# A change to a kernel

A Trainium2 kernel in raw Bass. Each change is traced through the code before it is run; then its result is given, and at the end why.

## The inputs

From the reference program:

~~~python
kernel_name = 'mk_flamingo_gated_d2_seqx_r4_4ac92a'
~~~

The reference program's inputs, by name, type and shape:

~~~text
x: float32 [8, 256, 256]
ctx_1024: float32 [8, 120, 256]
mask_Bx1xS2_bk0: bool [8, 1, 120]
mask_SxS2_fk0: float32 [256, 120]
mask_BxS2_bf0: bool [8, 120]
g_xattn: float32 [2]
g_ffn: float32 [2]
L0_xattn_Wq: float32 [256, 256]
L0_xattn_bq: float32 [256]
L0_xattn_Wk: float32 [256, 256]
L0_xattn_bk: float32 [256]
L0_xattn_Wv: float32 [256, 256]
L0_xattn_bv: float32 [256]
L0_xattn_Wo: float32 [256, 256]
L0_xattn_bo: float32 [256]
L0_ffn_Wq: float32 [16, 64, 256]
L0_ffn_Wk: float32 [16, 64, 256]
L0_ffn_Wv: float32 [8, 64, 256]
L0_ffn_Ws: float32 [16, 8, 256]
L0_ffn_Wd: float32 [16, 8, 256]
L0_ffn_Wo: float32 [8, 256, 64]
L1_xattn_W_q: float32 [256, 256]
L1_xattn_b_q: float32 [256]
L1_xattn_W_k: float32 [256, 256]
L1_xattn_b_k: float32 [256]
L1_xattn_W_v: float32 [256, 256]
L1_xattn_b_v: float32 [256]
L1_xattn_W_o: float32 [256, 256]
L1_xattn_b_o: float32 [256]
L1_ffn_Wg: float32 [256, 12]
L1_ffn_Wup: float32 [12, 256, 1024]
L1_ffn_bup: float32 [12, 1024]
L1_ffn_Wdown: float32 [12, 1024, 256]
L1_ffn_bdown: float32 [12, 256]
~~~

## The kernel

This version passes the check below. Parts that the changes do not touch are left out, as marked.

~~~python
from contextlib import ExitStack
import numpy as np
import concourse.bass as bass
from concourse import mybir
from concourse.alu_op_type import AluOpType as ALU
ACT = mybir.ActivationFunctionType
AX_X = mybir.AxisListType.X
F32 = mybir.dt.float32
F16 = mybir.dt.float16
BF16 = mybir.dt.bfloat16
I32 = mybir.dt.int32
U8 = mybir.dt.uint8
P = 128
SPLIT = 64.0
UNSPLIT = 1.0 / SPLIT ** 2
# ... lines 16 to 21 left out
B, SQ, D = 8, 256, 256
SK = 120
H = 16
DK = D // H
DH = 64
E0 = 8
E1, TOP1, HID = 12, 3, 1024
TILES = B * SQ // P
TPB = SQ // P
C = D // P
class Chain:
    def __init__(self, eng, sem, per=0, turn=0):
        self.eng, self.sem, self.base, self.per, self.n = eng, sem, turn * per, per, 0
# ... lines 35 to 37 left out
    def __call__(self, instruction):
        self.count(instruction)
        self.eng.wait_ge(self.sem, self.base + self.n)
# ... lines 41 to 44 left out
def bcast_mid(ap, n):
    return ap.unsqueeze(1).to_broadcast([ap.shape[0], n, ap.shape[1]])
def matmul3(pe, out, terms):
    last = None
# ... lines 49 to 51 left out
        last = pe.matmul(out, lhs[1], rhs[0], start=False, stop=(n == len(terms) - 1))
# ... lines 53 to 76 left out
SETUP_BANKS = 4
STRAIGHT_AFTER = 11
def setup_stage(nc, a, s):
    with ExitStack() as ctx:
        sb = lambda name, shape, dt=F32: ctx.enter_context(nc.sbuf_tensor(name, shape, dt))
        sem = lambda name: ctx.enter_context(nc.semaphore(name))
# ... lines 83 to 88 left out
        rows = sb("bias_rows", [8, P])
# ... lines 90 to 92 left out
        ps = ctx.enter_context(nc.psum_tensor("setup_psum", [P, SETUP_BANKS + 1, 512], F32))
        x_loaded = [sem(f"x_loaded{i}") for i in range(2)]
# ... lines 95 to 120 left out
        def _(sp):
            x = a["x"].rearrange("b (t p) d -> p (b t) d", p=P)
            n = TILES // 2
            for i in range(2):
                sp.dma_start(s.x[:, n * i:n * i + n, :], x[:, n * i:n * i + n, :]).then_inc(x_loaded[i], 16)
# ... lines 126 to 130 left out
        def _(act):
# ... lines 132 to 140 left out
            for g, (_, dst, _) in enumerate(groups):
                act.wait_ge(transposed, g + 1)
                act.activation(flat(dst[0]), ps[:, g % SETUP_BANKS, :], ACT.Copy, scale=SPLIT).then_inc(hi_made, 1)
                if g == STRAIGHT_AFTER:
                    act.wait_ge(w_loaded[6], 64)
                    for n in range(4):
                        act.activation(s.w0[n][:, 0], raw0[n][:], ACT.Copy, scale=SPLIT).then_inc(act_step, 1)
                    act.wait_ge(w_loaded[7], 16)
                    act.activation(s.wg[:, 0], rawwg[:], ACT.Copy, scale=SPLIT).then_inc(act_step, 1)
# ... lines 150 to 152 left out
        def _(pool):
            chain = Chain(pool, pool_step)
            chain(pool.memset(s.ident[:], 0.0))
            pool.affine_select(out=s.ident[:], in_=s.ident[:], compare_op=ALU.not_equal, fill=1.0, base=0,
                               pattern=[[-1, P]], channel_multiplier=1).then_inc(ident_made, 1)
# ... lines 158 to 164 left out
            for n, k in enumerate(("L0_xattn_bq", "L0_xattn_bk", "L1_xattn_b_q", "L1_xattn_b_k")):
                pool.dma_start(rows[2 * n:2 * n + 2, :], b2(k)).then_inc(small_loaded, 16)
# ... lines 167 to 174 left out
            pool.dma_start(s.bdown[:], a["L1_ffn_bdown"]).then_inc(small_loaded, 16)
            pool.dma_start(s.causal[:], a["mask_SxS2_fk0"].rearrange("(t p) k -> p t k", p=P)).then_inc(small_loaded, 16)
        @block.tensor
        def _(pe):
# ... lines 179 to 188 left out
            pe.transpose(ps[:, SETUP_BANKS, 8:8 + E1 * 8], rowsu[:], s.ident[0:E1 * 8, 0:E1 * 8]).then_inc(transposed, 1)
        @block.vector
        def _(dve):
# ... lines 192 to 194 left out
            for g, (_, dst, _) in enumerate(groups):
                if g < TILES:
                    if g % (TILES // 2) == 0:
                        dve.wait_ge(x_loaded[g // (TILES // 2)], 16)
# ... lines 199 to 222 left out
            for n in range(3):
                limb = bf16_part(left)
                left -= limb
                chain(dve.tensor_scalar(s.limb[:, n:n + 1], s.row_f[:], float(n), limb, ALU.is_equal, ALU.mult))
            chain(dve.tensor_reduce(s.first[:], s.limb[:], AX_X, ALU.add))
            dve.tensor_copy(s.mask_w[:, 1], s.first[:].to_broadcast([P, P]))
            dve.tensor_copy(s.ident_b[:], s.ident[:])
# ... lines 230 to 233 left out
            dve.tensor_scalar(s.tgu[:], s.tg[:], UNSPLIT, None, ALU.mult)
# ... lines 235 to 239 left out
def run_slots(eng, slot, drains):
    slot(0, 0, 0)
    slot(1, 0, 1)
    with eng.Fori(1, B // 2 - 1) as i:
        slot(2 * i, i, 0)
        slot(2 * i + 1, i, 1)
    slot(B - 2, B // 2 - 1, 0)
    slot(B - 1, B // 2 - 1, 1)
    for k in range(drains):
        slot(B + k, B // 2 + k // 2, k % 2)
# ... lines 250 to 262 left out
def xattn_stage(nc, a, s, layer):
    t = f"x{layer}_"
    w = (s.w0, s.w1)[layer]
    with ExitStack() as ctx:
        sb = lambda name, shape, dt=F32: ctx.enter_context(nc.sbuf_tensor(t + name, shape, dt))
        sem = lambda name: ctx.enter_context(nc.semaphore(t + name))
        two = lambda name, shape, dt=F32: [sb(f"{name}{i}", shape, dt) for i in range(2)]
        c_in = two("ctx", [SK, D])
        m_in = two("mask", [P, SK], U8)
        xn = two("xn", [P, TPB, D])
        xt = two("xt", [P, 2, C, SQ], F16)
        ct = two("ct", [P, 2, C, SK], F16)
        qf, kf = two("qf", [P, C, SQ]), two("kf", [P, C, SK])
        qt = two("qt", [P, 2, C, SQ], F16)
        ks = two("ks", [P, 2, C, SK], F16)
        km = two("km", [P, 2, C, 2, SK], F16)
        vf = two("vf", [SK, D])
        va = two("va", [SK, 2, H, DK + 1], F16)
        mb = two("mb", [P, SK], BF16)
        keep = two("keep", [P, SK])
        live = two("live", [P, 1])
        mx = two("mx", [P, HG])
        pr = two("pr", [P, HG, SK])
        pt = two("pt", [SK, 2, HG, P], F16)
# ... lines 287 to 289 left out
        zeros = sb("zeros", [P, WIDE])
        ps = ctx.enter_context(nc.psum_tensor(t + "ps", [P, 8, 512], F32))
        front, back = ps[:, 0, :], ps[:, 1, :]
        S = lambda u: ps[:, 2 + u % 2, 0:HG * SK].rearrange("p (h k) -> p h k", h=HG)
        PT = lambda u: ps[0:SK, 4 + u % 2, :].rearrange("p (h q) -> p h q", h=HG)
        O = lambda ti: ps[:, 6 + ti, 0:H * (DK + 1)].rearrange("p (h d) -> p h d", h=H)
# ... lines 296 to 315 left out
        rows_zeroed = sem("rows_zeroed") if layer == 1 else None
        step = sem("step")
        block = ctx.enter_context(nc.Block())
# ... lines 319 to 326 left out
        def _(sp):
            masks = (a["mask_Bx1xS2_bk0"].rearrange("b o k -> b (o k)"), a["mask_BxS2_bf0"])[layer]
            for b in range(B):
                if b >= 2:
                    sp.wait_ge(load_free, b - 1)
                sp.dma_start(c_in[b % 2][:], a["ctx_1024"][b]).then_inc(loaded[b % 2], 16)
# ... lines 333 to 339 stand in the diff
            chain = Chain(pool, ones_set)
            for par in range(2):
                chain(pool.memset(va[par][:, 0, :, DK:DK + 1], 1.0))
                chain(pool.memset(va[par][:, 1, :, DK:DK + 1], 0.0))
            chain(pool.memset(zeros[:], 0.0))
            chain(pool.memset(zeros[:, D:D + 1].bitcast(I32), TOKENS))
        @block.scalar
        def _(act):
            def evacuate(b, j):
                par = b % 2
                act.wait_ge(front_ready, XA_FRONT * b + j + 1)
                if j == XN_T:
                    ins = act.activation(xt[par][:, 0].rearrange("p c q -> p (c q)"), front, ACT.Copy, scale=SPLIT)
                elif j == CTX_T:
                    ins = act.activation(ct[par][:, 0].rearrange("p c k -> p (c k)"), front[:, 0:C * SK], ACT.Copy, scale=SPLIT)
                elif j == Q_T:
                    for to in (qf[par], qt[par][:, 0]):
                        for m in range(C):
                            ins = act.activation(to[:, m, :], front[:, m * SQ:(m + 1) * SQ], ACT.Identity,
                                                 bias=s.bqk[:, 4 * layer + m:4 * layer + m + 1], scale=UNSPLIT)
                else:
                    for m in range(C):
                        ins = act.activation(kf[par][:, m, :], front[:, m * SK:(m + 1) * SK], ACT.Identity,
                                             bias=s.bqk[:, 4 * layer + 2 + m:4 * layer + 3 + m], scale=UNSPLIT / DK ** 0.5)
                ins.then_inc(act_front, 1)
            def spread_keys(b):
                par = b % 2
                act.wait_ge(front_done, XA_FRONT_CREDIT + XA_FRONT * b + K_T + 1)
                for i in range(2):
                    ins = act.activation(km[par][:].rearrange("p l m h k -> p (l m) h k")[:, :, i, :],
                                         ks[par][:].rearrange("p l m k -> p (l m) k"), ACT.Copy, scale=s.odd_of[:, i:i + 1])
                ins.then_inc(km_ready, 1)
            def exps(b, u):
# ... lines 373 to 376 left out
                for h in range(HG):
                    ins = act.activation(pr[u % 2][:, h, :], S(u)[:, h, :], ACT.Exp, bias=mx[u % 2][:, h:h + 1])
                ins.then_inc(p_ready, 1)
            def pt_part(b, u):
# ... lines 381 to 384 left out
                act.activation(pt[u % 2][:, 0], PT(u), ACT.Copy, scale=SPLIT).then_inc(pt_hi, 1)
            def back_hi(b, ti):
                act.wait_ge(back_ready, BACK * b + 2 * ti + 1)
                act.activation(cnt[:, ti, 0], back[:, 0:D].rearrange("p (c q) -> p c q", c=C),
                               ACT.Copy).then_inc(act_back, 1)
# ... lines 390 to 407 left out
        def _(pe):
            pair = lambda ap, c, lo, n: tuple(ap[:, hl, c, lo:lo + n] for hl in range(2))
            def project(b, j):
                par = b % 2
                pe.wait_ge(front_done, XA_FRONT * b + j + 1)
                if j == XN_T:
                    pe.wait_ge(xn_ready, b + 1)
                    for c in range(C):
                        for ti in range(TPB):
                            last = pe.transpose(front[:, c * SQ + ti * P:c * SQ + (ti + 1) * P],
                                                xn[par][:, ti, c * P:(c + 1) * P], s.ident[:])
                elif j == CTX_T:
                    pe.wait_ge(loaded[par], 32 * (b // 2 + 1))
                    for c in range(C):
                        last = pe.transpose(front[:, c * SK:(c + 1) * SK], c_in[par][:, c * P:(c + 1) * P],
                                            s.ident[0:SK, 0:SK])
                elif j == V_:
                    last = matmul3(pe, front[0:SK, 0:D], [(pair(ct[par], c, 0, SK), pair(w[2], c, 0, D)) for c in range(C)])
                else:
                    wj, src, n = (w[0], xt[par], SQ) if j == Q_T else (w[1], ct[par], SK)
# ... lines 428 to 431 left out
            def score(b, u):
# ... lines 433 to 439 left out
                rows = slice(ROWS32 * r, ROWS32 * r + ROWS32)
                first = True
                if layer == 1:
                    for limb in range(3):
                        pe.matmul(S(u), s.ident_b[:], bcast_mid(s.causal_b[:, ti, limb, :], HG), start=first, stop=False)
                        first = False
                pe.matmul(S(u), s.mask_w[rows, layer, :], bcast_mid(mb[par][rows, :], HG), start=first, stop=False)
                for m in range(C):
                    for n, (ql, kl) in enumerate(((0, 0), (0, 1), (1, 0))):
                        last = pe.matmul(S(u)[:, 2 * m:2 * m + 2, :], qt[par][rows, ql, m, ti * P:ti * P + P],
# ... lines 450 to 512 left out
        def _(dve):
# ... lines 514 to 517 left out
            def normalised_x(b):
                for ti in range(TPB):
                    tile = TPB * b + ti
                    ins = dve.tensor_scalar(xn[b % 2][:, ti, :], s.x[:, tile, :], s.mv[:, tile, 0:1], s.rstd[:, tile:tile + 1],
                                            ALU.subtract, ALU.mult)
                ins.then_inc(xn_ready, 1)
# ... lines 524 to 587 left out
            def update(b, ti):
                j, tile = BACK * b + 2 * ti + 1, TPB * b + ti
                dve.wait_ge(back_ready, j + 1)
                dve.scalar_tensor_tensor(s.x[:, tile, :], back[:, 0:D], s.tgu[:, layer:layer + 1], s.x[:, tile, :],
                                         ALU.mult, ALU.add).then_inc(back_done, 1)
# ... lines 593 to 657 left out
SPREAD = 4
# ... lines 659 to 661 left out
def ffn_stage(nc, a, s):
# ... lines 663 to 668 left out
    with ExitStack() as ctx:
        sb = lambda name, shape, dt=F32: ctx.enter_context(nc.sbuf_tensor(t + name, shape, dt))
        sem = lambda name: ctx.enter_context(nc.semaphore(t + name))
        two = lambda name, shape, dt=F32: [sb(f"{name}{i}", shape, dt) for i in range(2)]
        xn = sb("xn", [P, TPB, D])
        xt = two("xt", [P, 2, C, SQ], F16)
# ... lines 675 to 701 left out
        ps = ctx.enter_context(nc.psum_tensor(t + "ps", [P, 8, 512], F32))
        bank = lambda use: ps[:, USE[use] % 2, :]
        S = lambda h: ps[:, 2 + h % 2, :].rearrange("p (t k) -> p t k", t=TPB)
# ... lines 705 to 736 left out
        def parts_of(use):
# ... lines 738 to 744 left out
            rows = v_row[:, SPREAD * r:SPREAD * r + SPREAD].rearrange("p g x c -> p (g x) c")
            return rows[:, :, 0:DH], rows[:, :, VW:VW + DH], 1.0 / SPLIT
        @block.sync
        def _(sp):
# ... lines 749 to 811 left out
            def slot(b, half, par):
                if b >= 1:
                    mask_back(b - 1, 1 - par)
                if b < B - 1:
                    values_out(b + 1)
                if b >= 1:
                    for ti in range(TPB):
                        heads_out(b - 1, ti)
                if b < B - 1:
                    values_back(b + 1)
                if b >= 1:
                    for ti in range(TPB):
                        heads_back(b - 1, ti)
                if b < B - 1:
                    mixes_out(b + 1, 1 - par)
                    mixes_back(b + 1)
                    for ti in range(TPB):
                        head_values(b + 1, 1 - par, ti)
# ... lines 830 to 832 left out
        def _(pool):
# ... lines 834 to 842 left out
            def rows(b):
# ... lines 844 to 858 left out
        def _(act):
# ... lines 860 to 866 left out
            def high(b, j):
# ... lines 868 to 871 left out
                if what == F_XN:
                    ins = act.activation(xt[b % 2][:, 0].rearrange("p c q -> p (c q)"), front, ACT.Copy, scale=SPLIT)
                elif what == F_GATES:
                    act.activation(g[:].rearrange("p a e -> p (a e)"), front, ACT.Copy, scale=UNSPLIT)
                    act.activation(mix[:], front.rearrange("p (t v h e) -> p t v h e", t=TPB, v=2, h=H)[:, :, 0],
                                   ACT.Exp, scale=-UNSPLIT).then_inc(act_high, 1)
                    return
                else:
# ... lines 880 to 884 left out
                    ins = act.activation(to, front.rearrange("p (a c) -> p a c", a=to.shape[1]), ACT.Copy, scale=scale)
                ins.then_inc(act_high, 1)
            def exps(b, h):
# ... lines 888 to 891 left out
                for ti in range(TPB):
                    ins = act.activation(pr[h % 2][:, ti, :], S(h)[:, ti, :], ACT.Exp, bias=nb[h % 2][:, ti:ti + 1])
                ins.then_inc(p_ready, 1)
            def heads_hi(b, ti):
# ... lines 896 to 898 left out
                act.activation(at_row[:, ti, :, 0:DH], at[:, ti].rearrange("p h x d -> p (h x) d"), ACT.Copy).then_inc(at_hi, 1)
            def back_hi(b, ti):
                use = b, (F_Z, ti)
                act.wait_ge(front_ready, USE[use] + 1)
                act.activation(zt[:, 0].rearrange("p c q -> p (c q)"), bank(use), ACT.Copy).then_inc(act_high, 1)
# ... lines 904 to 920 left out
        def _(pe):
            pair = lambda ap, c, lo, n: tuple(ap[:, hl, c, lo:lo + n] for hl in range(2))
            def score(b, h):
# ... lines 924 to 928 left out
                rows = slice(DH * (h % 2), DH * (h % 2) + DH)
# ... lines 930 to 1050 left out
        def _(dve):
# ... lines 1052 to 1090 left out
            def normalised_x(b):
                for ti in range(TPB):
                    tile = TPB * b + ti
                    ins = dve.tensor_scalar(xn[:, ti, :], s.x[:, tile, :], s.mv[:, tile, 0:1], s.rstd[:, tile:tile + 1],
                                            ALU.subtract, ALU.mult)
                ins.then_inc(xn_ready, 1)
# ... lines 1097 to 1146 left out
            def update(b, ti):
                use, tile = (b, (F_OUT, ti)), TPB * b + ti
                dve.wait_ge(front_ready, USE[use] + 1)
                dve.scalar_tensor_tensor(s.x[:, tile, :], bank(use)[:, 0:D], s.tgu[:, 2:3], s.x[:, tile, :],
                                         ALU.mult, ALU.add).then_inc(out_done, 1)
# ... lines 1152 to 1206 left out
BT = TPB * P
NB = (TOP1 * TILES * P + E1 * (BT - 1)) // BT
CHOICES = TOP1 * TILES
UP_PAIRS = M // 2
LAST_TURN = (NB - 4) // 2
# ... lines 1212 to 1225 stand in the diff
    with eng.Fori(1, LAST_TURN) as i:
        slot(2 * i + 1, 1, i)
        slot(2 * i + 2, 0, i + 1)
    for j in range(2 * LAST_TURN + 1, NB):
        slot(j, j % 2, j // 2)
def moe_stage(nc, a, s, out):
    t = "m_"
    rows_in = s.rows_in
    with ExitStack() as ctx:
        sb = lambda name, shape, dt=F32: ctx.enter_context(nc.sbuf_tensor(t + name, shape, dt))
# ... lines 1236 to 1255 stand in the diff
        self.uraw, self.draw, self.us, self.dsp, self.bue = uraw, draw, us, dsp, bue
        self.u_loaded = [sem(f"u_loaded{i}") for i in range(2)]
        self.d_loaded = [sem(f"d_loaded{i}") for i in range(2)]
        self.up_hi, self.up_split = sem("up_hi"), sem("up_split")
        self.down_hi, self.down_split = sem("down_hi"), sem("down_split")
        self.u_ready, self.y_ready = sem("u_ready"), sem("y_ready")
    def load_up(self, sp, j, par, turn=0, first=False):
        e = sp.value_load(self.expert_of[0:1, bass.ds(j, 1)], min_val=0, max_val=E1 - 1)
        if not first:
            sp.wait_ge(self.up_split, j + 1)
        sp.dma_start(self.uraw[par][:],
                     self.a["L1_ffn_Wup"][bass.ds(e, 1)].rearrange("o (c p) h -> (o p) c h", p=P)).then_inc(self.u_loaded[par], 16)
    def load_down(self, sp, j, par, turn=0, first=False):
        e = sp.value_load(self.expert_of[0:1, bass.ds(j, 1)], min_val=0, max_val=E1 - 1)
        if not first:
            sp.wait_ge(self.down_split, j + 1)
        sp.dma_start(self.draw[par][:],
                     self.a["L1_ffn_Wdown"][bass.ds(e, 1)].rearrange("o (m p) d -> (o p) m d", p=P)).then_inc(self.d_loaded[par], 16)
    def split_up_hi(self, act, j, par, turn, first=False):
        act.wait_ge(self.u_loaded[par], 16 * (turn + 1))
        if not first:
            act.wait_ge(self.u_ready, UP_PAIRS * (j + 1))
        act.activation(self.us[par][:, 0], self.uraw[par][:], ACT.Copy, scale=SPLIT).then_inc(self.up_hi, 1)
    def split_down_hi(self, act, j, par, turn, first=False):
        act.wait_ge(self.d_loaded[par], 16 * (turn + 1))
        if not first:
            act.wait_ge(self.y_ready, TPB * (j + 1))
        act.activation(self.dsp[par][:, 0], self.draw[par][:], ACT.Copy, scale=SPLIT).then_inc(self.down_hi, 1)
    def split_up_lo(self, dve, j, par, turn=0):
        e = dve.value_load(self.expert_of[0:1, bass.ds(j, 1)], min_val=0, max_val=E1 - 1)
        dve.tensor_copy(self.bue[par][:].unsqueeze(1), self.s.bup[:, bass.ds(e, 1), :])
        dve.wait_ge(self.up_hi, j + 1)
        dve.scalar_tensor_tensor(self.us[par][:, 1], self.uraw[par][:], SPLIT, self.us[par][:, 0],
                                 ALU.mult, ALU.subtract).then_inc(self.up_split, 1)
    def split_down_lo(self, dve, j, par, turn=0):
# ... lines 1291 to 1297 stand in the diff
        sem("cw_exp"), sem("cwt_ready"), sem("cwt_done"), sem("b_ready"), sem("b_done"))
    dve_step = sem("dve_step")
    cw_ready, shifted = sem("cw_ready"), sem("shifted")
# ... lines 1301 to 1309 stand in the diff
        token = sb("token", [P, TILES], I32)
        g, work, hit = (sb(n, [P, TILES, E1]) for n in ("g", "work", "hit"))
        chosen = sb("chosen", [P, TOP1, TILES, E1])
        picked = sb("picked", [P, TOP1, TILES, E1])
        sel, cw = sb("sel", [P, TILES, E1]), sb("cw", [P, TILES, E1])
        cw_out = xn[:, :, D + 1:D + META]
        sel16 = sb("sel16", [P, TILES, E1], F16)
        before, ones = sb("before", [P, P], F16), sb("ones", [P, P], F16)
        place = sb("place", [P, TILES, E1])
# ... lines 1319 to 1325 stand in the diff
        tr = lambda k: ps[:, k % 2, :]
# ... lines 1327 to 1332 stand in the diff
            chain = Chain(pool, masks_made)
            pool.memset(ones[:], 1.0)
            chain(pool.memset(before[:], 1.0))
            pool.iota(nth[:], [[1, NB]], base=0, channel_multiplier=0)
            pool.memset(xn[:, :, D + META:WIDE], 0.0)
# ... lines 1338 to 1351 stand in the diff
            for j in range(2):
                weights.load_down(sp, j, j, first=True)
            sp.wait_ge(b_done, TILES)
            sp.dma_start(out.rearrange("b (t p) d -> p (b t) d", p=P), s.x[:]).then_inc(out_based, 16)
            sp.wait_ge(out_based, 16)
        @block.scalar
        def _(act):
            for k in range(B):
                act.wait_ge(tr_ready, k + 1)
                if k >= 2:
                    act.wait_ge(gate_done, k - 1)
                act.activation(xt[k % 2][:, 0], tr(k).rearrange("p (c q) -> p c q", c=C),
                               ACT.Copy, scale=SPLIT).then_inc(tr_hi, 1)
            act.wait_ge(shifted, 1)
# ... lines 1366 to 1372 stand in the diff
        @block.tensor
        def _(pe):
            def gate(k):
                pe.wait_ge(tr_done, k + 1)
                for ti in range(TPB):
                    last = matmul3(pe, G[:, TPB * k + ti, :],
                                   [(tuple(xt[k % 2][:, hl, c, ti * P:(ti + 1) * P] for hl in range(2)),
                                     tuple(s.wg[:, hl, c, :] for hl in range(2))) for c in range(C)])
                last.then_inc(gate_done, 1)
            for k in range(B):
# ... lines 1383 to 1385 left out
                for c in range(C):
                    for ti in range(TPB):
                        last = pe.transpose(tr(k)[:, c * SQ + ti * P:c * SQ + (ti + 1) * P],
                                            xn[:, TPB * k + ti, c * P:(c + 1) * P], s.ident[:])
                last.then_inc(tr_ready, 1)
                if k >= 1:
                    gate(k - 1)
            gate(B - 1)
            pe.wait_ge(masks_made, 2)
            pe.wait_ge(sel_ready, 1)
            pe.matmul(RANK, before[:], sel16[:], start=True, stop=False)
            for tile in range(TILES - 1):
                pe.matmul(RANK[:, tile + 1:, :], ones[:], bcast_mid(sel16[:, tile, :], TILES - 1 - tile),
                          start=False, stop=(tile == TILES - 2))
            for tile in range(TILES):
# ... lines 1401 to 1417 stand in the diff
            dve.scalar_tensor_tensor(xt[k % 2][:, 1], tr(k).rearrange("p (c q) -> p c q", c=C),
                                     SPLIT, xt[k % 2][:, 0], ALU.mult, ALU.subtract).then_inc(tr_done, 1)
        @block.vector
        def _(dve):
            chain = Chain(dve, dve_step)
            dve.sem_inc(weights.up_split, 2)
            dve.sem_inc(weights.down_split, 2)
            for k in range(B):
                for ti in range(TPB):
                    tile = TPB * k + ti
                    ins = dve.tensor_scalar(xn[:, tile, 0:D], s.x[:, tile, :], s.mv[:, tile, 0:1],
                                            s.rstd[:, tile:tile + 1], ALU.subtract, ALU.mult)
                ins.then_inc(xn_ready, 1)
# ... lines 1431 to 1434 left out
            chain(dve.tensor_scalar(g[:], G, UNSPLIT, None, ALU.mult))
            src = g[:]
            for r in range(TOP1):
                most = top[:, min(r, 1), :]
                chain(dve.tensor_reduce(most, src, AX_X, ALU.max))
                chain(dve.tensor_tensor(hit[:], src, bcast(most, E1), ALU.is_equal))
                chain(dve.tensor_tensor(hit[:], hit[:], bcast_mid(s.rank[:], TILES), ALU.mult))
                chain(dve.tensor_reduce(top[:, 2, :], hit[:], AX_X, ALU.max))
                chain(dve.tensor_tensor(chosen[:, r], hit[:], bcast(top[:, 2, :], E1), ALU.is_equal))
                if r < TOP1 - 1:
                    chain(dve.scalar_tensor_tensor(work[:], chosen[:, r], MASKED, src, ALU.mult, ALU.add))
                    src = work[:]
            chain(dve.tensor_tensor(sel[:], chosen[:, 0], chosen[:, 1], ALU.add))
# ... lines 1448 to 1454 stand in the diff
            chain(dve.tensor_tensor(cw[:], work[:], sel[:], ALU.mult))
            chain(dve.tensor_reduce(top[:, 1, :], cw[:], AX_X, ALU.add))
            chain(dve.reciprocal(top[:, 2, :], top[:, 1, :]))
            chain(dve.tensor_scalar(top[:, 2, :], top[:, 2, :], s.tg[:, 3:4], None, ALU.mult))
            dve.tensor_tensor(cw_out, cw[:], bcast(top[:, 2, :], E1), ALU.mult).then_inc(cw_ready, 1)
            dve.wait_ge(counted, 1)
            chain(dve.tensor_scalar(filled[:], TOTAL, float(BT - 1), None, ALU.add))
            chain(dve.tensor_scalar(filled[:], filled[:], BT.bit_length() - 1, None, ALU.logical_shift_right))
            chain(dve.tensor_copy(blocks[:], filled[:]))
            chain(dve.tensor_copy(ends[:, 0:1], blocks[:, 0:1]))
            for e in range(1, E1):
                chain(dve.tensor_tensor(ends[:, e:e + 1], ends[:, e - 1:e], blocks[:, e:e + 1], ALU.add))
            chain(dve.tensor_tensor(start[:], ends[:], blocks[:], ALU.subtract))
            chain(dve.scalar_tensor_tensor(place[:], bcast_mid(start[:], TILES), float(BT), RANK, ALU.mult, ALU.add))
# ... lines 1469 to 1495 stand in the diff
    xt_hi, xt_split = sem("xt_hi"), sem("xt_split")
    u_ready = sem("u_ready")
    h_gelu = sem("h_gelu")
    h_hi, h_done = sem("h_hi"), sem("h_done")
    y_ready = sem("y_ready")
    y_done = sem("y_done")
    block = ctx.enter_context(nc.Block())
    U = lambda q: ps[:, q, :].rearrange("p (m k) -> p m k", m=2)
    T = ps[:, UP_PAIRS, :]
    Y = lambda ti: ps[:, UP_PAIRS + 1 + ti, 0:D]
    def ahead(j, par, turn, n, do):
        if not isinstance(j, int) or j + n < NB:
            do(j + n, (par + n) % 2, turn + (par + n) // 2)
    @block.sync
# ... lines 1510 to 1530 stand in the diff
    def _(pool):
# ... lines 1532 to 1542 stand in the diff
            pool.wait_ge(y_added[par], 32 * ((NB + 1 - par) // 2))
    @block.scalar
    def _(act):
        act.sem_inc(h_gelu, UP_PAIRS)
        up_part = lambda j, par, turn: weights.split_up_hi(act, j, par, turn)
        down_part = lambda j, par, turn: weights.split_down_hi(act, j, par, turn)
        def rows_part(j, par, turn):
            act.wait_ge(turned, 2 + j + 1)
            act.activation(xt[par][:, 0].rearrange("p c q -> p (c q)"), T, ACT.Copy, scale=SPLIT).then_inc(xt_hi, 1)
        def gelus(j, par, turn):
            for q in range(UP_PAIRS):
                act.wait_ge(u_ready, UP_PAIRS * (j + 2) + q + 1)
                act.wait_ge(h_done, UP_PAIRS * j + q + 1)
                for m in range(2):
                    ins = act.activation(hf[:, q, m, :], U(q)[:, m, :], ACT.Gelu, bias=weights.bue[par][:, 2 * q + m:2 * q + m + 1],
                                         scale=UNSPLIT)
                ins.then_inc(h_gelu, 1)
# ... lines 1560 to 1562 left out
        def slot(j, par, turn):
            ahead(j, par, turn, 2, up_part)
            ahead(j, par, turn, 1, gelus)
            ahead(j, par, turn, 2, rows_part)
            ahead(j, par, turn, 1, down_part)
        run_blocks(act, slot)
    @block.tensor
    def _(pe):
        pe.sem_inc(u_ready, 2 * UP_PAIRS)
# ... lines 1572 to 1583 stand in the diff
            pe.wait_ge(xt_split, 1 + j + 1)
            for q in range(UP_PAIRS):
                pe.wait_ge(h_gelu, UP_PAIRS * j + q + 1)
                for m in (2 * q, 2 * q + 1):
                    last = matmul3(pe, U(q)[:, m % 2, :],
                                   [(tuple(weights.us[par][:, hl, k, m * P:(m + 1) * P] for hl in range(2)),
                                     tuple(xt[par][:, hl, k, :] for hl in range(2))) for k in range(C)])
                last.then_inc(u_ready, 1)
        def down(j, par, turn):
            pe.wait_ge(h_done, UP_PAIRS * (j + 2))
            pe.wait_ge(down_split, 2 + j + 1)
            for ti in range(TPB):
                pe.wait_ge(y_done, TPB * j + ti + 1)
                matmul3(pe, Y(ti),
                        [(tuple(hs[par][:, hl, m, ti * P:(ti + 1) * P] for hl in range(2)),
                          tuple(weights.dsp[par][:, hl, m, :] for hl in range(2))) for m in range(M)]).then_inc(y_ready, 1)
        turn_rows(0, 0, 0)
        turn_rows(1, 1, 0)
        up(0, 0, 0)
        def slot(j, par, turn):
# ... lines 1604 to 1610 stand in the diff
        dve.sem_inc(h_done, UP_PAIRS)
        dve.sem_inc(y_done, TPB)
        up_part = lambda j, par, turn: weights.split_up_lo(dve, j, par)
        down_part = lambda j, par, turn: weights.split_down_lo(dve, j, par)
        def rows_part(j, par, turn):
            dve.wait_ge(xt_hi, j + 1)
            dve.scalar_tensor_tensor(xt[par][:, 1].rearrange("p c q -> p (c q)"), T, SPLIT,
                                     xt[par][:, 0].rearrange("p c q -> p (c q)"),
                                     ALU.mult, ALU.subtract).then_inc(xt_split, 1)
        def hidden(j, par, turn):
            for q in range(UP_PAIRS):
                n = UP_PAIRS * j + q
                dve.wait_ge(h_gelu, UP_PAIRS + n + 1)
                if q == 0:
                    dve.wait_ge(y_ready, TPB * (j + 1))
                dve.tensor_scalar(hs[par][:, 0, 2 * q:2 * q + 2, :], hf[:, q], SPLIT, None, ALU.mult).then_inc(h_hi, 1)
                dve.wait_ge(h_hi, n + 1)
                dve.scalar_tensor_tensor(hs[par][:, 1, 2 * q:2 * q + 2, :], hf[:, q], SPLIT, hs[par][:, 0, 2 * q:2 * q + 2, :],
# ... lines 1629 to 1644 stand in the diff
            ahead(j, j % 2, j // 2, 2, up_part)
            ahead(j, j % 2, j // 2, 1, hidden)
            ahead(j, j % 2, j // 2, 2, rows_part)
            ahead(j, j % 2, j // 2, 1, down_part)
        output(NB - 1)
OUTPUTS = {"out": ((B, SQ, D), F32)}
def build(nc, a, out):
    s = Store()
    with ExitStack() as ctx:
        sb = lambda name, shape, dt=F32: ctx.enter_context(nc.sbuf_tensor(name, shape, dt))
        s.x = sb("x", [P, TILES, D])
# ... lines 1656 to 1661 left out
        s.wg = sb("wg", [P, 2, C, E1], F16)
        s.ident = sb("ident", [P, P])
        s.head_of = sb("head_of", [P, 8])
        s.odd_of = sb("odd_of", [P, 2])
        s.row, s.row_f, s.first, s.limb = sb("row", [P, 1], I32), sb("row_f", [P, 1]), sb("first", [P, 1]), sb("limb", [P, 3])
        s.e16 = sb("e16", [P, P], F16)
        s.mask_w = sb("mask_w", [P, 2, P], BF16)
        s.ident_b = sb("ident_b", [P, P], BF16)
        s.causal_b = sb("causal_b", [P, TPB, 3, SK], BF16)
# ... lines 1671 to 1677 stand in the diff
        s.bdown = sb("bdown", [E1, D])
        s.causal = sb("causal", [P, TPB, SK])
        s.tg, s.tgu = sb("tg", [P, 4]), sb("tgu", [P, 4])
        s.mv, s.mvs, s.bn = sb("mv", [P, TILES, 2]), sb("mvs", [P, 2]), sb("bn", [P, 6])
        s.xs = sb("xs", [P, D])
        s.var, s.nt, s.rstd = sb("var", [P, TILES]), sb("nt", [P, TILES]), sb("rstd", [P, TILES])
# ... lines 1684 to 1693 left out
def store_stage(nc, a, s, out):
    with ExitStack() as ctx:
        done = ctx.enter_context(nc.semaphore("out_stored"))
        block = ctx.enter_context(nc.Block())
# ... lines 1698 to 1708 left out
def kernel(**inputs):
# ... lines 1710 to 1715 left out
    for name in _INS:
        v = _np.ascontiguousarray(inputs[name])
        arrays[f"in_{name}"] = v
        drams[name] = nc.dram_tensor(f"in_{name}", v.shape, _mybir.dt.from_np(v.dtype), kind="ExternalInput").ap()
    out = nc.dram_tensor("out_0", (B, SQ, D), F32, kind="ExternalOutput").ap()
# ... lines 1721 to 1723 left out
~~~

## The check

Each version is built for the chip and then run in the instruction-level simulator with its race detector on. The run must end, and the outputs must be finite and agree with the reference within bounds. A version can fail by a data race, a semaphore race, a deadlock, NaN or inf, wrong values, a read of memory that it has not written, or a refusal by the build. The simulator fills memory that was never written with NaN and refuses most reads of bytes that still belong to an earlier tile.

## Change 1, to the kernel above

~~~diff
--- before.py
+++ after.py
@@ -333,7 +333,7 @@
                 sp.dma_start(m_in[b % 2][:], masks[b:b + 1, :].partition_broadcast(P)).then_inc(loaded[b % 2], 16)
             if layer == 1:
                 sp.wait_ge(ones_set, 6)
-                sp.dma_start(s.rows_in.rearrange("(n p) d -> p n d", p=P), bcast_mid(zeros[:], NB * TPB)).then_inc(rows_zeroed, 16)
+                sp.dma_start(s.rows_in[0:1, :], zeros[0:1, :]).then_inc(rows_zeroed, 16)
                 sp.wait_ge(rows_zeroed, 16)
         @block.gpsimd
         def _(pool):
@@ -1212,14 +1212,18 @@
 TOKENS = TILES * P
 META = 1 + E1
 WIDE = 272
-RING = 8
+RING = 6
+AHEAD = 3
+COLUMNS = NB * TPB
+HOT_GROUP = 8
 ROUTE_SEMS = ("xn_ready", "tr_ready", "tr_hi", "tr_done", "gate_done", "cw_exp", "cwt_ready",
               "cwt_done", "b_ready", "b_done", "dve_step", "cw_ready", "shifted", "masks_made",
-              "sel_ready", "counted", "slots_ready", "experts_ready", "sent", "out_based")
+              "sel_ready", "counted", "experts_ready", "hot_ready", "map_ready", "map_done",
+              "table_written", "out_based")
 EXPERT_SEMS = ("up_hi", "up_split", "down_hi", "down_split", "turned", "xt_hi", "xt_split", "u_ready",
                "h_gelu", "h_hi", "h_done", "y_ready", "y_done")
-LOAD_SEMS = (*(f"{n}{i}" for n in ("u_loaded", "d_loaded", "x_loaded", "y_added") for i in range(2)),
-             *(f"meta_loaded{i}" for i in range(RING)))
+LOAD_SEMS = (*(f"{n}{i}" for n in ("u_loaded", "d_loaded", "y_added") for i in range(2)),
+             *(f"x_loaded{i}" for i in range(RING)))
 def run_blocks(eng, slot):
     for j in range(3):
         slot(j, j % 2, j // 2)
@@ -1236,20 +1240,25 @@
         sems = {name: ctx.enter_context(nc.semaphore(t + name))
                 for name in (*ROUTE_SEMS, *EXPERT_SEMS, *LOAD_SEMS)}
         sem = lambda name: sems[name]
-        slot_of = sb("slot_of", [P, CHOICES], I32)
+        row_of = sb("row_of", [P, COLUMNS], I32)
         expert_of = sb("expert_of", [1, NB], I32)
         with ExitStack() as work:
             buf = lambda name, shape, dt=F32: work.enter_context(nc.sbuf_tensor(t + name, shape, dt))
             two = lambda name, shape, dt=F32: [buf(f"{name}{i}", shape, dt) for i in range(2)]
             uraw, draw = two("uraw", [P, C, HID]), two("draw", [P, M, D])
             us, dsp = two("us", [P, 2, C, HID], F16), two("ds", [P, 2, M, D], F16)
-            xg = two("xg", [P, TPB, D])
+            xg = [buf(f"xg{i}", [P, TPB, WIDE]) for i in range(RING)]
             xt = two("xt", [P, 2, C, BT], F16)
             ps = work.enter_context(nc.psum_tensor(t + "ps", [P, 8, 512], F32))
             bue = two("bue", [P, M])
             weights = ExpertWeights(a, s, sem, uraw, draw, us, dsp, bue, expert_of)
-            route(nc, s, t, sem, ps, xt, rows_in, slot_of, expert_of, weights, out)
-            run_experts(nc, s, t, sem, work, ps, xg, xt, rows_in, out, weights)
+            route(nc, s, t, sem, ps, xt, xg, rows_in, row_of, expert_of, weights, out)
+            run_experts(nc, s, t, sem, work, ps, xg, xt, rows_in, row_of, out, weights)
+def gather_rows(pool, j, sem, xg, rows_in, row_of):
+    for ti in range(TPB):
+        column = j * TPB + ti
+        pool.indirect_dma_start(xg[j % RING][:, ti, :], None, rows_in[:, :],
+                                bass.IndirectOffsetOnAxis(row_of[:, column:column + 1], 0)).then_inc(sem(f"x_loaded{j % RING}"), 16)
 class ExpertWeights:
     def __init__(self, a, s, sem, uraw, draw, us, dsp, bue, expert_of):
         self.a, self.s, self.expert_of = a, s, expert_of
@@ -1291,7 +1300,7 @@
         dve.wait_ge(self.down_hi, j + 1)
         dve.scalar_tensor_tensor(self.dsp[par][:, 1], self.draw[par][:], SPLIT, self.dsp[par][:, 0],
                                  ALU.mult, ALU.subtract).then_inc(self.down_split, 1)
-def route(nc, s, t, sem, ps, xt, rows_in, slot_of, expert_of, weights, out):
+def route(nc, s, t, sem, ps, xt, xg, rows_in, row_of, expert_of, weights, out):
     xn_ready, tr_ready, tr_hi, tr_done = sem("xn_ready"), sem("tr_ready"), sem("tr_hi"), sem("tr_done")
     gate_done = sem("gate_done")
     cw_exp, cwt_ready, cwt_done, b_ready, b_done = (
@@ -1301,9 +1310,9 @@
     masks_made = sem("masks_made")
     sel_ready = sem("sel_ready")
     counted = sem("counted")
-    slots_ready = sem("slots_ready")
     experts_ready = sem("experts_ready")
-    sent, out_based = sem("sent"), sem("out_based")
+    hot_ready, map_ready, map_done = sem("hot_ready"), sem("map_ready"), sem("map_done")
+    table_written, out_based = sem("table_written"), sem("out_based")
     with ExitStack() as prep:
         sb = lambda name, shape, dt=F32: prep.enter_context(nc.sbuf_tensor(t + name, shape, dt))
         xn = sb("xn", [P, TILES, WIDE])
@@ -1319,7 +1328,14 @@
         top = sb("top", [P, 3, TILES])
         filled, blocks, ends = sb("filled", [P, E1], I32), sb("blocks", [P, E1]), sb("ends", [P, E1])
         start = sb("start", [P, E1])
-        slot_f = sb("slot_f", [P, CHOICES])
+        slot_f, slot_i = sb("slot_f", [P, CHOICES]), sb("slot_i", [P, CHOICES], I32)
+        lane_i, column_i = sb("lane_i", [P, CHOICES], I32), sb("column_i", [P, CHOICES], I32)
+        lane_f, column_f = sb("lane_f", [P, CHOICES]), sb("column_f", [P, CHOICES])
+        lanes_i, lanes = sb("lanes_i", [P, P], I32), sb("lanes", [P, P], F16)
+        row_i, row_f = sb("row_i", [P, TILES], I32), sb("row_f", [P, TILES])
+        lane_hot = sb("lane_hot", [P, CHOICES, P], F16)
+        column_hot = weights.dsp[1][:].rearrange("p l m d -> p (l m d)")[:, 0:CHOICES * COLUMNS].rearrange(
+            "p (n k) -> p n k", n=CHOICES)
         nth, nth_f = sb("nth", [1, NB], I32), sb("nth_f", [1, NB])
         past, expert_f = sb("past", [1, NB, E1]), sb("expert_f", [1, NB])
         cwt = sb("cwt", [E1, TILES * P])
@@ -1327,6 +1343,9 @@
         G = ps[:, 2, 0:TILES * E1].rearrange("p (t e) -> p t e", t=TILES)
         RANK = ps[:, 3, 0:TILES * E1].rearrange("p (t e) -> p t e", t=TILES)
         TOTAL = ps[:, 4, 0:E1]
+        CW_T = lambda q: ps[0:E1, 5 + q % 2, :]
+        MAP = ps[:, 7, 0:COLUMNS]
+        BASE = lambda tile: ps[:, tile % 2, 0:D]
         block = prep.enter_context(nc.Block())
         @block.gpsimd
         def _(pool):
@@ -1338,14 +1357,18 @@
             pool.iota(token[:], [[P, TILES]], base=0, channel_multiplier=1)
             pool.affine_select(out=before[:], in_=before[:], compare_op=ALU.is_ge, fill=0.0, base=-1,
                                pattern=[[1, P]], channel_multiplier=-1).then_inc(masks_made, 1)
-            pool.wait_ge(slots_ready, 1)
-            pool.wait_ge(cw_ready, 1)
-            for n in range(CHOICES):
-                pool.indirect_dma_start(rows_in[:, :], bass.IndirectOffsetOnAxis(slot_of[:, n:n + 1], 0),
-                                        xn[:, n % TILES, :], None).then_inc(sent, 16)
-            pool.wait_ge(sent, 16 * CHOICES)
+            pool.iota(row_i[:], [[P, TILES]], base=1, channel_multiplier=1)
+            chain(pool.iota(lanes_i[:], [[1, P]], base=0, channel_multiplier=0))
+            pool.tensor_copy(row_f[:], row_i[:])
+            chain(pool.tensor_copy(lanes[:], lanes_i[:]))
+            pool.wait_ge(table_written, 16)
+            pool.wait_ge(map_done, 1)
+            for j in range(AHEAD):
+                gather_rows(pool, j, sem, xg, rows_in, row_of)
         @block.sync
         def _(sp):
+            sp.wait_ge(cw_ready, 1)
+            sp.dma_start(rows_in[1:1 + TOKENS, :].rearrange("(t p) d -> p t d", p=P), xn[:]).then_inc(table_written, 16)
             sp.wait_ge(experts_ready, 1)
             for j in range(2):
                 weights.load_up(sp, j, j, first=True)
@@ -1366,7 +1389,7 @@
             act.activation(work[:], work[:], ACT.Exp).then_inc(cw_exp, 1)
             for q in range(TILES // 4):
                 act.wait_ge(cwt_ready, q + 1)
-                act.activation(cwt[:, q * 512:(q + 1) * 512], ps[0:E1, 4 + q, :], ACT.Copy).then_inc(cwt_done, 1)
+                act.activation(cwt[:, q * 512:(q + 1) * 512], CW_T(q), ACT.Copy).then_inc(cwt_done, 1)
             weights.split_up_hi(act, 0, 0, 0, first=True)
             weights.split_up_hi(act, 1, 1, 0, first=True)
             weights.split_down_hi(act, 0, 0, 0, first=True)
@@ -1401,17 +1424,23 @@
                 last = pe.matmul(TOTAL, ones[:], sel16[:, tile, :], start=(tile == 0), stop=(tile == TILES - 1))
             last.then_inc(counted, 1)
             pe.wait_ge(cw_ready, 1)
-            pe.wait_ge(slots_ready, 1)
             for q in range(TILES // 4):
+                if q >= 2:
+                    pe.wait_ge(cwt_done, q - 1)
                 for ti in range(4):
-                    last = pe.transpose(ps[0:E1, 4 + q, ti * P:(ti + 1) * P], cw_out[:, 4 * q + ti, :], s.ident[:])
+                    last = pe.transpose(CW_T(q)[:, ti * P:(ti + 1) * P], cw_out[:, 4 * q + ti, :], s.ident[:])
                 last.then_inc(cwt_ready, 1)
+            for n in range(CHOICES):
+                if n % HOT_GROUP == 0:
+                    pe.wait_ge(hot_ready, n // HOT_GROUP + 1)
+                last = pe.matmul(MAP, lane_hot[:, n, :], column_hot[:, n, :], start=(n == 0), stop=(n == CHOICES - 1))
+            last.then_inc(map_ready, 1)
             for tile in range(TILES):
                 if tile % 4 == 0:
                     pe.wait_ge(cwt_done, tile // 4 + 1)
                 if tile >= 2:
                     pe.wait_ge(b_done, tile - 1)
-                pe.matmul(ps[:, 2 + tile % 2, 0:D], cwt[:, tile * P:(tile + 1) * P], s.bdown[:],
+                pe.matmul(BASE(tile), cwt[:, tile * P:(tile + 1) * P], s.bdown[:],
                           start=True, stop=True).then_inc(b_ready, 1)
         def lo_part(dve, k):
             dve.wait_ge(tr_hi, k + 1)
@@ -1448,7 +1477,7 @@
             chain(dve.tensor_tensor(sel[:], sel[:], chosen[:, 2], ALU.add))
             dve.tensor_copy(sel16[:], sel[:]).then_inc(sel_ready, 1)
             dve.tensor_tensor(work[:], g[:], bcast(top[:, 0, :], E1), ALU.subtract).then_inc(shifted, 1)
-            dve.wait_ge(masks_made, 2)
+            dve.wait_ge(masks_made, 4)
             dve.tensor_copy(nth_f[:], nth[:])
             dve.tensor_copy(xn[:, :, D].bitcast(I32), token[:])
             dve.wait_ge(cw_exp, 1)
@@ -1469,27 +1498,35 @@
             for r in range(TOP1):
                 chain(dve.tensor_tensor(picked[:, r], chosen[:, r], place[:], ALU.mult))
             chain(dve.tensor_reduce(slot_f[:], picked[:].rearrange("p r t e -> p (r t) e"), AX_X, ALU.add))
-            dve.tensor_copy(slot_of[:], slot_f[:]).then_inc(slots_ready, 1)
+            chain(dve.tensor_copy(slot_i[:], slot_f[:]))
+            dve.tensor_scalar(lane_i[:], slot_i[:], P - 1, None, ALU.bitwise_and)
+            chain(dve.tensor_scalar(column_i[:], slot_i[:], P.bit_length() - 1, None, ALU.logical_shift_right))
+            dve.tensor_copy(lane_f[:], lane_i[:])
+            chain(dve.tensor_copy(column_f[:], column_i[:]))
             chain(dve.tensor_tensor(past[:], bcast(nth_f[:], E1), bcast_mid(ends[0:1, :], NB), ALU.is_ge))
             chain(dve.tensor_reduce(expert_f[:], past[:], AX_X, ALU.add))
             dve.tensor_scalar(expert_of[:], expert_f[:], float(E1 - 1), None, ALU.min).then_inc(experts_ready, 1)
+            for n in range(CHOICES):
+                dve.tensor_scalar(lane_hot[:, n, :], lanes[:], lane_f[:, n:n + 1], None, ALU.is_equal)
+                ins = dve.tensor_scalar(column_hot[:, n, :], lanes[:, 0:COLUMNS], column_f[:, n:n + 1],
+                                        row_f[:, n % TILES:n % TILES + 1], ALU.is_equal, ALU.mult)
+                if n % HOT_GROUP == HOT_GROUP - 1:
+                    ins.then_inc(hot_ready, 1)
+            dve.wait_ge(map_ready, 1)
+            dve.tensor_copy(row_of[:], MAP).then_inc(map_done, 1)
             dve.wait_ge(experts_ready, 1)
+            weights.split_up_lo(dve, 0, 0)
             for tile in range(TILES):
                 dve.wait_ge(b_ready, tile + 1)
-                dve.tensor_tensor(s.x[:, tile, :], s.x[:, tile, :], ps[:, 2 + tile % 2, 0:D], ALU.add).then_inc(b_done, 1)
-            dve.wait_ge(b_done, TILES)
-            weights.split_up_lo(dve, 0, 0)
-            weights.split_up_lo(dve, 1, 1)
-            weights.split_down_lo(dve, 0, 0)
-def run_experts(nc, s, t, sem, ctx, ps, xg, xt, rows_in, out, weights):
+                dve.tensor_tensor(s.x[:, tile, :], s.x[:, tile, :], BASE(tile), ALU.add).then_inc(b_done, 1)
+def run_experts(nc, s, t, sem, ctx, ps, xg, xt, rows_in, row_of, out, weights):
     sb = lambda name, shape, dt=F32: ctx.enter_context(nc.sbuf_tensor(t + name, shape, dt))
     two = lambda name, shape, dt=F32: [sb(f"{name}{i}", shape, dt) for i in range(2)]
     hf = sb("hf", [P, UP_PAIRS, 2, BT])
     hs = two("hs", [P, 2, M, BT], F16)
     yo = two("yo", [P, TPB, D])
-    meta = [sb(f"meta{i}", [P, TPB, META]) for i in range(RING)]
-    x_loaded, y_added = ([sem(f"{n}{i}") for i in range(2)] for n in ("x_loaded", "y_added"))
-    meta_loaded = [sem(f"meta_loaded{i}") for i in range(RING)]
+    x_loaded = [sem(f"x_loaded{i}") for i in range(RING)]
+    y_added = [sem(f"y_added{i}") for i in range(2)]
     out_based = sem("out_based")
     up_split, down_split = weights.up_split, weights.down_split
     turned = sem("turned")
@@ -1510,21 +1547,10 @@
     def _(sp):
         load_up = lambda j, par, turn: weights.load_up(sp, j, par)
         load_down = lambda j, par, turn: weights.load_down(sp, j, par)
-        def load_rows(j):
-            rows = rows_in[j * BT:(j + 1) * BT, :].rearrange("(t p) d -> p t d", p=P)
-            if j >= 2:
-                sp.wait_ge(turned, 2 + j - 1)
-            sp.dma_start(xg[j % 2][:], rows[:, :, 0:D]).then_inc(x_loaded[j % 2], 16)
-            if j >= RING:
-                sp.wait_ge(y_added[j % 2], 32 * ((j - RING) // 2 + 1))
-            sp.dma_start(meta[j % RING][:], rows[:, :, D:D + META]).then_inc(meta_loaded[j % RING], 16)
-        for j in range(3):
-            load_rows(j)
         load_up(2, 0, 1)
         for j in range(NB):
             if j + 3 < NB:
                 load_up(j + 3, (j + 3) % 2, 0)
-                load_rows(j + 3)
             if j + 2 < NB:
                 load_down(j + 2, j % 2, 0)
     @block.gpsimd
@@ -1532,11 +1558,13 @@
         rows_of = out.rearrange("b s d -> (b s) d")
         pool.wait_ge(out_based, 16)
         for j in range(NB):
+            if j + AHEAD < NB:
+                gather_rows(pool, j + AHEAD, sem, xg, rows_in, row_of)
             pool.wait_ge(y_done, TPB * (j + 2))
             if j >= 1:
                 pool.wait_ge(y_added[1 - j % 2], 32 * ((j + 1) // 2))
             for ti in range(TPB):
-                pool.indirect_dma_start(rows_of, bass.IndirectOffsetOnAxis(meta[j % RING][:, ti, 0:1].bitcast(I32), 0),
+                pool.indirect_dma_start(rows_of, bass.IndirectOffsetOnAxis(xg[j % RING][:, ti, D:D + 1].bitcast(I32), 0),
                                         yo[j % 2][:, ti, :], None, bounds_check=TOKENS - 1, oob_is_err=False,
                                         compute_op=ALU.add).then_inc(y_added[j % 2], 16)
         for par in range(2):
@@ -1572,12 +1600,12 @@
         pe.sem_inc(y_ready, 2 * TPB)
         pe.sem_inc(turned, 2)
         def turn_rows(j, par, turn):
-            pe.wait_ge(x_loaded[par], 16 * (turn + 1))
+            pe.wait_ge(x_loaded[j % RING], 16 * TPB * (j // RING + 1))
             pe.wait_ge(xt_split, j + 1)
             for c in range(C):
                 for ti in range(TPB):
                     last = pe.transpose(T[:, c * BT + ti * P:c * BT + (ti + 1) * P],
-                                        xg[par][:, ti, c * P:(c + 1) * P], s.ident[:])
+                                        xg[j % RING][:, ti, c * P:(c + 1) * P], s.ident[:])
             last.then_inc(turned, 1)
         def up(j, par, turn):
             pe.wait_ge(up_split, 2 + j + 1)
@@ -1604,7 +1632,8 @@
             ahead(j, par, turn, 1, up)
             ahead(j, par, turn, 2, turn_rows)
             down(j, par, turn)
-        run_blocks(pe, slot)
+        for j in range(NB):
+            slot(j, j % 2, j // 2)
     @block.vector
     def _(dve):
         dve.sem_inc(xt_split, 1)
@@ -1629,16 +1658,18 @@
                                          ALU.mult, ALU.subtract).then_inc(h_done, 1)
         def output(j):
             e = dve.value_load(weights.expert_of[0:1, j:j + 1], min_val=0, max_val=E1 - 1)
-            dve.wait_ge(meta_loaded[j % RING], 16 * (j // RING + 1))
+            dve.wait_ge(x_loaded[j % RING], 16 * TPB * (j // RING + 1))
             if j >= 2:
                 dve.wait_ge(y_added[j % 2], 32 * (j // 2))
             for ti in range(TPB):
                 dve.wait_ge(y_ready, TPB * (j + 2) + ti + 1)
-                dve.tensor_scalar(yo[j % 2][:, ti, :], Y(ti), meta[j % RING][:, ti, bass.ds(e + 1, 1)], UNSPLIT,
+                dve.tensor_scalar(yo[j % 2][:, ti, :], Y(ti), xg[j % RING][:, ti, bass.ds(e + D + 1, 1)], UNSPLIT,
                                   ALU.mult, ALU.mult).then_inc(y_done, 1)
         rows_part(0, 0, 0)
         rows_part(1, 1, 0)
+        up_part(1, 1, 0)
         hidden(0, 0, 0)
+        down_part(0, 0, 0)
         for j in range(NB):
             if j >= 1:
                 output(j - 1)
@@ -1671,7 +1702,7 @@
         s.bo16 = sb("bo16", [P, 2, 2, D], F16)
         s.stage_step = ctx.enter_context(nc.semaphore("stage_step"))
         s.rank = sb("rank", [P, E1])
-        s.rows_in = nc.dram_tensor("expert_in", (NB * BT, WIDE), F32).ap()
+        s.rows_in = nc.dram_tensor("expert_in", (1 + TOKENS, WIDE), F32).ap()
         s.bqk = sb("bqk", [P, 8])
         s.bup = sb("bup", [P, E1, HID // P])
         s.bv, s.bo = sb("bv", [P, 2, D]), sb("bo", [P, 2, D])
~~~

### Trace

Step 1. The hunks, in order.
- xattn sync: the layer 1 zero fill of `rows_in` shrinks to row 0.
- Constants: RING=6, AHEAD=3, COLUMNS=NB*TPB, HOT_GROUP=8, with changed semaphore names.
- moe_stage: `row_of`, six `xg` buffers of [P,2,272], and a new `gather_rows`.
- route tiles: lane/column/row tiles, `lane_hot`, and `column_hot` laid over `dsp[1]`. PSUM: CW_T in banks 5/6, MAP in 7, BASE in 0/1.
- route Pool: two iotas and two copies on `masks_made`, then three gathers. Sync writes the table from `xn`.
- route PE, ACT, DVE: bank changes, one-hot matmuls, map copy, and two weight splits moved out of the block.
- run_experts: the `meta` ring is gone. Gathers run ahead on Pool, waits use `x_loaded[j % RING]`, PE is unrolled, and `rows_in` has 2049 rows.

Step 2. Numbers. TILES=16 and CHOICES=48. NB = (6144+3060)//256 = 35, so COLUMNS=70. `column_hot` needs 48*70=3360 fp16 elements, and `dsp[1]` holds 2*8*256=4096, so it fits. MAP takes 70 fp32 of bank 7. The SBUF growth is about 8 KiB of `xg` plus about 14 KiB inside prep. The full total cannot be formed from the printed lines.

Step 3. Table contents. Does the row 0 write leave a token that scatters into `out`? `zeros[:, D:D+1]` holds TOKENS, `ones_set` 6 covers both memsets, and `bounds_check=TOKENS - 1, oob_is_err=False` drops that row. Rows 1..2048 come from `xn[:]`: columns 0..255, 256 and 257..268 from DVE before `cw_ready`, and 269..271 from the Pool memset. DVE waits on `masks_made` before producing `cw_ready`, so the table DMA has all its bytes.

Step 4. Map arithmetic. Slot 300 gives lane 44 and column 2, thus block 1, ti 0, p 44, which matches `j * TPB + ti`. `row_i` spans 1..2048, all exact in fp16. Index n is r*TILES+t, so `n % TILES` is the tile. Each slot has one contributor, so the fp32 sum is exact, and empty slots give 0. The two pointer scalars `column_f` and `row_f` have the same dtype, fp32, as the Trainium skill's VectorE page requires of two in one instruction.

Step 5. PSUM. CW_T q=2 reuses bank 5 after `cwt_done` >= 1, and q=3 reuses bank 6 after 2. BASE reuses the `tr` banks: `gate(k)` waited `tr_done`, which follows both readers. RANK (3) and TOTAL (4) are left alone while DVE reads them. MAP is read after `map_ready`. No two engines meet in a bank.

Step 6. Pool setup, by hand. `chain = Chain(pool, masks_made)` starts with n=0. `__call__` counts, then waits `self.base + self.n`, and base is 0. The body of `count` is left out; its use elsewhere (six calls, `ones_set` 6) fits one increment and n+1.
- `chain(pool.memset(before[:], 1.0))`: semaphore 1, n=1, wait >= 1.
- `affine_select(...).then_inc(masks_made, 1)`: semaphore 2, but n stays 1, since this increment bypasses the chain.
- `pool.iota(row_i[:], ...)`: no increment.
- `chain(pool.iota(lanes_i[:], ...))`: its completion makes 3, while n becomes 2 and the wait is >= 2.

So that wait is met by the affine_select, one increment early. What follows is `pool.tensor_copy(row_f[:], row_i[:])` and `chain(pool.tensor_copy(lanes[:], lanes_i[:]))`. Neither iota is known to be complete when these are released.

Step 7. Does anything else order them? The next wait, >= 3, comes after both copies. Program order on Pool remains. The Trainium skill's GPSIMD page says completion does not hold back the next Pool instruction. It warns specifically about partitions that another core wrote. These reads stay in the same partitions, so each core meets its own writes in turn; the page does not name that as stale. For a detector that orders through semaphores, however, iota write and copy read form an unordered read-after-write pair. The chained `memset(before)` ahead of its in-place affine_select, also within the same partitions, shows a wait spent on exactly this dependence. The suspicion stands.

Step 8. Consumers of `masks_made`. Total increments are 4. The DVE wait of 4 needs all of them, so `lanes` and, earlier in the queue, `row_f` are finished. PE's wait of 2 still means the affine_select. The increments come from one engine in queue order, so these waits are sound; only Pool's own wait is off by one.

Step 9. Hot groups. DVE increments `hot_ready` at n=7,15,...,47, six times. PE waits 1 at n=0 and 6 at n=40. DVE waits `map_ready` only after issuing all 48 pairs. `lane_f` and `column_f` precede through the chain. `split_up_lo(0)` waits `up_hi`, which ACT reaches after four CW_T copies that need only PE transposes. No cycle forms.

Step 10. Ring. Gather 6 is issued at Pool j=3 into `xg[0]`. Iteration 1 waited `y_added[0]` >= 32 (scatter 0 landed), and iteration 2 waited `y_done` >= 8, so output 0 has read its column. The middle trip j=17 writes slot 20%6=2, last used by block 14, whose scatter was waited at j=15. The last gather is 34 at j=31, slot 4, last used by block 28 and closed at j=29. `x_loaded` counts 32 per use, and both gathers must land in full to reach it.

Step 11. Moved splits. PE `up(1)` needs `up_split` >= 4: 2 initial, 1 from route, 1 from `up_part(1, 1, 0)` after `rows_part(1)`, which needs only `turn_rows(1)`. `down(0)` needs `down_split` >= 3 from `down_part(0)` after `hidden(0)`, which depends on `up(0)`. `load_up(3)` needs 4 and `load_down(2)` needs 3; both arrive. `dsp[1]` is first overwritten by ACT in the later block, after MAP.

Step 12. Weighing. The map, banks, ring and moved splits hold. The one open place is Pool's `chain(pool.iota(lanes_i[:], ...))`, whose wait of 2 is satisfied by the affine_select. It leaves `row_i` and `lanes_i` written and read with no semaphore between. If Pool program order counts as an ordering within the same partitions, the version would pass. The forecast is a reported data race there, before the gathers.

Verdict before the run: it fails with a data race (chance of passing: 40 in 100).

### Result

The version failed with a data race.

~~~text
RaceCondition: Single-core race (core 0)
READ(m_row_i) without proper synchronization with prior op WRITE(m_row_i) which is Pool instruction #97, but this READ is only synchronized with Pool instructions through #96.
Prior Instruction I-18509 :  PL Iota out=[dt.int32@m_row_i_set:[[16, 128], [1, 16]]] pattern=[[128, 16]] base=1 channel_multiplier=1 
Current Instruction I-18512 :  PL TensorCopy wait:S[m_masks_made]>=2 out=[dt.float32@m_row_f_set:[[16, 128], [1, 16]]] in=[dt.int32@m_row_i_set:[[16, 128], [1, 16]]] 
~~~

## Trying a fix

Step 6 found this fault. The message's I-18512, the copy to `m_row_f`, waits `S[m_masks_made]>=2`, met by the affine_select (likely Pool #96), not by iota #97, I-18509. Counting the affine_select in `chain` makes the following waits 3 and 4, keeping the total of 4.

~~~diff
--- before.py
+++ after.py
@@ -1356,6 +1356,6 @@
             pool.memset(xn[:, :, D + META:WIDE], 0.0)
             pool.iota(token[:], [[P, TILES]], base=0, channel_multiplier=1)
-            pool.affine_select(out=before[:], in_=before[:], compare_op=ALU.is_ge, fill=0.0, base=-1,
-                               pattern=[[1, P]], channel_multiplier=-1).then_inc(masks_made, 1)
+            chain(pool.affine_select(out=before[:], in_=before[:], compare_op=ALU.is_ge, fill=0.0, base=-1,
+                                     pattern=[[1, P]], channel_multiplier=-1))
             pool.iota(row_i[:], [[P, TILES]], base=1, channel_multiplier=1)
             chain(pool.iota(lanes_i[:], [[1, P]], base=0, channel_multiplier=0))
~~~

The wait before the copies becomes 3, reached only when the `lanes_i` iota, queued behind the `row_i` iota, completes. The last chained wait becomes 4, so the totals for PE's wait of 2 and DVE's wait of 4 stay valid. The left-out `count` likely adds one, as `ones_set` 6 suggests. No space is added. The main risk is a second race hidden behind this one, in the gathers or the ring; by the recounted waits those appear ordered. Chance of passing: 82 in 100.

The patched version passed the check.

The run confirms that counting the `affine_select` closes the race and that the totals for PE and DVE still suffice in the simulator; the patched version was not run on a chip. The patch cures the fault and keeps the whole change. The two added iotas now wait for the `affine_select`, whose output they do not read. No other printed chain shows the same slip.

## Why change 1 failed

The deciding rule comes from the message, with the arithmetic from the code: for the race detector, a Pool read after a Pool write of the same bytes needs a wait that covers that write, or an explicit drain between them. In the starting kernel no chained call followed the bare increment, so the chain's lag released nothing early.

Chip harm is unsettled: both tiles start at partition 0, so each core reads its own partitions. The Trainium skill's GPSIMD page warns of partitions that a different core wrote.

The trace in hindsight. Steps 6 and 7 decided it, and both hold: the increment that "bypasses the chain" leaves the wait short, and the copies have no other order. Step 6 inferred the left-out `count` from other uses; the wait printed in the message confirms that one call adds one. The doubt in step 7, whether Pool program order suffices, is settled for the checker and not for the chip. Recounted: NB = 9204 // 256 = 35, COLUMNS = 70, and 48 * 70 = 3360 elements fit within 4096. The patched version keeps the map, banks, ring and moved splits, and its pass agrees with steps 4, 5, 10 and 11 in the simulator.

To carry over. When instructions are added to a counted wait chain after a bare increment of the chain's own semaphore, recount each wait against every increment already made. Check too that the producer of each operand lies at or before the increment that meets the wait.
